# A change to a kernel

A Trainium2 kernel in raw Bass. Each change is traced through the code before it is run; then its result is given, and at the end why.

## The inputs

From the reference program:

~~~python
kernel_name = 'mk_gnn_ffn_d1_gnn_r32_d356f4'
~~~

The reference program's inputs, by name, type and shape:

~~~text
x: float32 [10000, 512]
src: int32 [10000]
dst: int32 [10000]
L0_gnn_W_self: float32 [3, 512, 512]
L0_gnn_W_neigh: float32 [3, 512, 512]
L0_gnn_b: float32 [3, 512]
L0_ffn_Wg: float32 [512, 8]
L0_ffn_W1: float32 [8, 512, 64]
L0_ffn_b1: float32 [8, 64]
L0_ffn_W2: float32 [8, 64, 512]
L0_ffn_b2: float32 [8, 512]
L0_ffn_ln_g: float32 [512]
L0_ffn_ln_b: float32 [512]
L0_ffn_out_g: float32 [512]
L0_ffn_out_b: float32 [512]
~~~

## The kernel

This version passes the check below. Parts that the changes do not touch are left out, as marked.

~~~python
from contextlib import ExitStack
import concourse.bass as bass
from concourse import mybir
ALU = mybir.AluOpType
ACT = mybir.ActivationFunctionType
AX = mybir.AxisListType
F32 = mybir.dt.float32
F16 = mybir.dt.float16
I32 = mybir.dt.int32
U32 = mybir.dt.uint32
P = 128
N = 10000
E = 10000
D = 512
KC = D // P
LAYERS = 3
EXPERTS = 8
HIDDEN = 64
EPT = P - 1
T = -(-E // EPT)
TN = -(-N // P)
# ... lines 22 to 28 stand in the diff
CARRY = 2.0 ** 14
WUP = 2.0 ** 12
LN_UP = 2.0 ** 10
H_UP = 2.0 ** 14
FF_UP = 2.0 ** 13
Y_LN, Y_H = 2.0 ** 8, 2.0 ** 13
ROOT_D = 22.63
class Tile:
    def __init__(self, U, j, k, run=0):
        self.U, self.j, self.k, self.run = U, j, k, run
# ... lines 39 to 46 left out
    def slot(self, ring):
        return self.k % ring
    def landed(self, ring):
        before = self.run * ((T + ring - 1 - self.k % ring) // ring)
        return 16 * (self.j * (self.U // ring) + self.k // ring + 1 + before)
def run_steps(eng, U, tiles, stages, begin, end, run=0):
    offs = [o for o, _ in stages]
    first = U if min(offs) >= 0 else U * (-(-(2 - min(offs)) // U))
    last = first + (tiles - 1 - max(max(offs), 0) - first) // U * U
    lo, hi = max(first, -(-begin // U) * U), min(last, end // U * U)
    def step(j, k, peeled):
        for off, f in stages:
            if not peeled or 0 <= k + off < tiles:
                f(Tile(U, j, k + off, run))
    if hi - lo < 2 * U:
        lo = hi = end
    for t in range(begin, lo):
        step(0, t, True)
    if lo < hi:
        with eng.Fori(lo // U, hi // U) as j:
            for k in range(U):
                step(j, k, False)
    for t in range(hi, end):
        step(0, t, True)
# ... lines 71 to 76 stand in the diff
def hold(eng, done, *waits):
    for _, n in waits:
        if not isinstance(n, int):
            eng.lower_val(n)
    eng.wait_ge(done, 1)
    for sem, n in waits:
        if not (isinstance(n, int) and n <= 0):
            eng.wait_ge(sem, n)
# ... lines 85 to 88 left out
        self.s2 = [sem(f"p0_s2{i}") for i in range(2)]
# ... lines 90 to 99 left out
        self.yhi = sem("p0_yhi")
        self.ylo = sem("p0_ylo")
        self.sp = sem("p0_own")
        self.sev = sem("p0_self")
# ... lines 104 to 110 left out
        self.s2 = [sem(f"s2{i}") for i in range(2)]
# ... lines 112 to 115 left out
        self.smat = sem("smat")
# ... lines 117 to 130 left out
        self.yhi = sem("yhi")
        self.ylo = sem("ylo")
        self.sp = sem("own")
        self.sev = sem("self")
# ... lines 135 to 181 left out
def build(nc, x, src, dst, W_self, W_neigh, b, Wg, W1, b1, W2, b2, ln_g, ln_b, out_g, out_b, out):
    with ExitStack() as ctx:
# ... lines 184 to 187 left out
        def sem(name):
            return ctx.enter_context(nc.semaphore(name))
# ... lines 190 to 194 left out
        info = dram("node_info", [N, 2], F32)
        table = dram("slot_table", [SLOTS, 2], F32)
        NAMES = ["n0", "s0", "n1", "s1", "n2", "s2", "w1", "w2"]
        WT = {n: sb(f"w_{n}", [P, 2, KC, D], F16) for n in NAMES}
        wg16 = sb("wg16", [P, KC, 2 * EXPERTS], F16)
        b2s = sb("b2s", [3 * EXPERTS, D], F16)
        raw = sb("raw", [P, 2, KC, D])
        sq = sb("sq", [P, KC, D])
        ups = sb("ups", [P, 16])
        downs = sb("downs", [P, 16])
        nrm = sb("nrm", [P, 16])
        cmax = sb("cmax", [P, 16])
        bias = sb("bias", [P, LAYERS, D])
        b1b = sb("b1b", [P, D])
        ogb = sb("ogb", [P, D])
        obb = sb("obb", [P, D])
        wgr = sb("wgr", [P, KC, EXPERTS])
        wgs = sb("wgs", [P, KC, EXPERTS])
        bgb = sb("bgb", [P, EXPERTS])
        b2r = sb("b2r", [3 * EXPERTS, D])
        b2h = sq[0:3 * EXPERTS, 3, 0:D // 2].bitcast(F16)
        sqb2 = sb("sqb2", [EXPERTS, D])
        rowmask = sb("rowmask", [3 * EXPERTS, 1])
        gcol = sb("gcol", [P, KC])
        bcol = sb("bcol", [P, KC])
        bmat = sb("bmat", [P, KC, P])
        small = sb("small", [P, 16])
        ones = sb("ones", [P, P])
        iden = sb("iden", [P, P])
        iden16 = sb("iden16", [P, P], F16)
        upper = sb("upper", [P, P])
        iota_i = sb("iota_i", [P, 3 * P], I32)
        iota_row = sb("iota_row", [P, P])
        iota127 = sb("iota127", [P, P])
        edge_no = sb("edge_no", [P, EPT])
        node_no_i = sb("node_no_i", [NP_, NF], I32)
        node_no = sb("node_no", [NP_, NF])
        tile128 = sb("tile128", [P, 1])
        rowval = sb("rowval", [P, 1])
        halfpow = sb("halfpow", [P, 2])
        mhalf2 = sb("mhalf2", [P, 2])
        expo = sb("expo", [P, 1], U32)
# ... lines 237 to 247 left out
        X = [sb(f"X{i}", [P, D]) for i in range(2)]
# ... lines 249 to 251 left out
        HH = [sb(f"HH{i}", [P, 2, D], F16) for i in range(2)]
        HT = [sb(f"HT{i}", [P, 2, KC, P], F16) for i in range(2)]
# ... lines 254 to 266 left out
        c2row = sb("c2row", [2, P], F16)
        b1s = sb("b1s", [2, D], F16)
        b1h = sq[0:2, 3, 0:D // 2].bitcast(F16)
        psA = [ps(f"psA{i}", [P, D]) for i in range(2)]
        psT = [ps(f"psT{i}", [P, 2, KC, P], F16) for i in range(2)]
        psY = [ps(f"psY{i}", [P, D]) for i in range(2)]
        psS = [ps(f"psS{i}", [P, D]) for i in range(2)]
        s_const = sem("s_const")
        s_constv = sem("s_constv")
        s_wload = [sem(f"s_wload{i}") for i in range(2)]
# ... lines 277 to 283 stand in the diff
        s_scale = sem("s_scale")
        s_whi = sem("s_whi")
        s_wlo = sem("s_wlo")
        s_bload = sem("s_bload")
        s_dv = sem("s_dv")
        s_pl = sem("s_pl")
        s_bm = sem("s_bm")
        s_ffb = sem("s_ffb")
        s_wgain = sem("s_wgain")
        s_epad = sem("s_epad")
        s_eload = sem("s_eload")
        s_tab = sem("s_tab")
        s_tabp = sem("s_tabp")
        s_infoz = sem("s_infoz")
        s_sc = [sem(f"s_scat{i}") for i in range(2)]
        s_nload = sem("s_nload")
        s_tload = sem("s_tload")
        s_tinit = sem("s_tinit")
        s_scat_in = sem("s_scat_in")
        s_scat_cp = sem("s_scat_cp")
        s_tables = sem("s_tables")
        def view(at, parts, n, dt=F32):
# ... lines 306 to 312 left out
        dstT = view(P * 18, P, 80, U32)
        infoT = view(P * 19, P, 160).rearrange("p (t two) -> p t two", two=2)
# ... lines 315 to 318 left out
        stot = view(P * 27, T, 1)
        smat = view(P * 28, T, NP_)
        iu = view(P * 29, T, 2 * T)
        NB = 0
        nI = view(NB, NP_, 2 * NF).rearrange("p (k two) -> p k two", two=2)
        nZ, nCZ, nR, nSL, nDG = (view(NB + P * (2 + i), NP_, NF) for i in range(5))
        Fj = view(NB + P * 7, NP_, T)
        S1 = view(NB + P * 8, NP_, T)
        slotT = view(P * 9, P, 80, U32)
        ndT = view(P * 10, P, 160).rearrange("p (t two) -> p t two", two=2)
        tI = view(P * 12, T, 2 * P).rearrange("p (k two) -> p k two", two=2)
        tA = view(P * 14, T, P)
        tB = view(P * 15, T, P)
# ... lines 332 to 335 left out
        C = {n: i for i, n in enumerate(NAMES)}
        CG, CB = 8, 9
        FINAL = 10
        NPREP = 10
        ctx.enter_context(nc.allow_non_contiguous_dma(reason="the layernorm's gain and bias, as columns"))
        block = ctx.enter_context(nc.Block())
        EX_ = EXPERTS
# ... lines 343 to 354 left out
        FH = [rawf[:, D * (2 + i):D * (3 + i)].bitcast(F16).rearrange("p (a n) -> p a n", a=2) for i in range(2)]
# ... lines 356 to 373 left out
        def products(eng, acc, lhs, w, stop=True):
            n = 0
            for c in range(KC):
                for a, bpart in ((0, 0), (0, 1), (1, 0)):
                    mm = eng.matmul(acc, lhs[:, a, c, :], w[:, bpart, c, :], start=(n == 0),
# ... lines 379 to 382 left out
        def _(sp):
# ... lines 384 to 390 left out
            sp.dma_start(info.rearrange("(p k) two -> p (k two)", p=NP_), zero).then_inc(s_tinit, 16)
            sp.dma_start(table.rearrange("(p k) two -> p k two", p=T), tinit).then_inc(s_tinit, 16)
            sp.dma_start(bcol[:, :], ln_b.rearrange("(c p) -> p c", p=P)).then_inc(s_bload, 16)
            sp.dma_start(gcol[:, :], ln_g.rearrange("(c p) -> p c", p=P)).then_inc(s_bload, 16)
            for l in range(LAYERS):
                sp.dma_start(bias[:, l, :], b[l, :].partition_broadcast(P)).then_inc(s_bload, 16)
            sp.dma_start(b1b[:, :], b1.rearrange("e h -> (e h)").partition_broadcast(P)).then_inc(s_bload, 16)
            sp.dma_start(ogb[:, :], out_g.partition_broadcast(P)).then_inc(s_bload, 16)
            sp.dma_start(obb[:, :], out_b.partition_broadcast(P)).then_inc(s_bload, 16)
# ... lines 400 to 406 stand in the diff
                to = raw[:, m % 2, :, :]
                if name == "w1":
                    for c in range(KC):
                        sp.dma_start(to[:, c, :].rearrange("p (e h) -> p e h", e=EX_),
                                     W1[:, c * P:(c + 1) * P, :].rearrange("e p h -> p e h")).then_inc(s_wload[m % 2], 16)
                elif name == "w2":
                    w2f = W2.rearrange("e h d -> (e h) d")
                    for c in range(KC):
                        sp.dma_start(to[:, c, :], w2f[c * P:(c + 1) * P, :]).then_inc(s_wload[m % 2], 16)
                else:
# ... lines 417 to 422 stand in the diff
                rows = P if not (isinstance(t.t, int) and t.t == TN - 1) else NLAST
                sp.dma_start(X[t.slot(2)][0:rows, :], x[bass.ds(t.t * P, rows), :]).then_inc(s.x[t.slot(2)], 16)
            def store(t):
                rows = P if not (isinstance(t.t, int) and t.t == TN - 1) else NLAST
                sp.wait_ge(s.yhi, (t + 1).n)
                sp.wait_ge(s.ylo, (t + 1).n)
# ... lines 429 to 435 stand in the diff
                if l == 2:
                    for i in range(2):
                        sp.wait_ge(q.s2[i], 16 * ((T + 1 - i) // 2))
                def load_self(t, s=s, l=l):
                    after(sp, s.r, (t + -1).n)
                    sp.dma_start(Sl[t.slot(2)][:, :], Sd[l - 1][bass.ds(t.t * P, P), :]).then_inc(s.xs[t.slot(2)], 16)
                def store_self(t, s=s, l=l):
                    sp.wait_ge(s.sev, (t + 1).n)
# ... lines 444 to 456 left out
        def _(pool):
            node_limit = pool.alloc_register("node_limit")
            slot_limit = pool.alloc_register("slot_limit")
# ... lines 460 to 462 left out
            def link(ins):
                n[0] += 1
                ins.then_inc(s_pl, 1)
                pool.wait_ge(s_pl, n[0])
# ... lines 467 to 483 left out
            link(pool.memset(rowmask[:, :], 1.0))
            pool.memset(rowmask[0:1, :], 1.0).then_inc(s_const, 1)
            def columns(index, value, to, limit, rows, i, at, count, copied):
                pool.tensor_copy(cpI[i][0:rows, 0:count], index[0:rows, bass.ds(at, count)]).then_inc(s_scat_cp, 1)
                pool.tensor_copy(cpV[i][0:rows, 0:count, :], value[0:rows, bass.ds(at, count), :]
                                 ).then_inc(s_scat_cp, 1)
                hold(pool, s_const, (s_scat_cp, copied))
                for k in range(count):
# ... lines 492 to 528 stand in the diff
                U = 4
                last = ph[l - 1]
                tiles = TN if l == 1 else T
                for i in range(2):
                    pool.wait_ge(last.ys[i], (2 if l == 3 else 1) * 16 * ((tiles + 1 - i) // 2))
                    if l == 1:
                        pool.wait_ge(last.s2[i], 16 * ((tiles + 1 - i) // 2))
# ... lines 536 to 581 left out
            def own(t):
                return Tile(t.U, t.j, t.k)
# ... lines 584 to 610 left out
            def put_out(t):
# ... lines 612 to 617 left out
                pool.indirect_dma_start(out[:, :], bass.IndirectOffsetOnAxis(ap=idx[2][i][:, 0:1], axis=0),
                                        OUT[i], None, bounds_check=node_limit, oob_is_err=False
                                        ).then_inc(f3.out[i], 16)
            run_tiles(pool, 8, T, [(3, rs_of), (4, norm), (-4, zr_of), (-1, hs_of), (-5, put_out), (7, gather),
                                   (5, by_node), (1, xob)], 2)
            for i in range(2):
# ... lines 624 to 631 stand in the diff
                after(act, s_cn, m)
# ... lines 633 to 645 stand in the diff
                act.wait_ge(s.rr, (t + 1).n)
                after(act, s.tr, (t + -1).n)
                act.activation(HH[i][:, 0, :], R[i][:, :], ACT.Copy, scale=LN_UP).then_inc(s.hhi, 1)
            def yhi(t, l):
                i = t.slot(2)
                s = ph[l]
                act.wait_ge(s.y, (t + 1).n)
                if not (isinstance(t.t, int) and t.t < 2):
# ... lines 654 to 660 stand in the diff
                if isinstance(t.t, int) and t.t == T - 1:
                    return
                act.wait_ge(s.agg, (t + 1).n)
                o = nxt.slot(GRING)
                act.wait_ge(s.g[o], nxt.landed(GRING))
                act.activation(G[o][0:1, 0:D], psA[0 if l == 3 else i][0:1, :], ACT.Copy, scale=1.0 / CARRY
# ... lines 667 to 691 left out
            def own(t):
                return Tile(t.U, t.j, t.k)
# ... lines 694 to 740 left out
        def _(dve):
            n = [0]
            def link(ins):
                n[0] += 1
                ins.then_inc(s_dv, 1)
                dve.wait_ge(s_dv, n[0])
# ... lines 747 to 761 left out
            def scales(c, k):
                dve.wait_ge(s_nrm, k)
                if c == C["w1"]:
                    link(dve.tensor_reduce(small[:, 2:3], b1b[:, :], AX.X, ALU.max, apply_absolute_value=True))
                    link(dve.tensor_scalar(nrm[:, c:c + 1], small[:, 2:3], 1.0 / 32, nrm[:, c:c + 1], ALU.mult, ALU.max))
                bits = nrm[:, c:c + 1].bitcast(U32)
                link(dve.tensor_scalar(expo[:, :], bits, 0x7F800000, None, ALU.bitwise_and))
                link(dve.tensor_scalar(downs[:, c:c + 1], expo[:, :].bitcast(F32), 0.5 / WUP, None, ALU.mult))
                link(dve.tensor_scalar(ups[:, c:c + 1].bitcast(U32), expo[:, :], 0x7F800000, None, ALU.bitwise_xor))
                return dve.tensor_scalar(ups[:, c:c + 1], ups[:, c:c + 1], WUP, None, ALU.mult)
# ... lines 772 to 804 left out
            link(dve.memset(infoT[:, 79:80, :], 0.0))
            link(dve.tensor_copy(colT[:, :], psA[1][:, 0:T]))
            link(dve.tensor_copy(infoT[:, 0:T, 0], psA[1][:, T:2 * T]))
            link(dve.tensor_copy(infoT[:, 0:T, 1], psA[1][:, 2 * T:3 * T]))
            link(dve.tensor_copy(dstT[:, 0:T], psA[1][:, 3 * T:4 * T]))
            dve.tensor_copy(srcT[:, :], psA[1][:, 4 * T:5 * T]).then_inc(s_scat_in, 1)
            dve.wait_ge(s_bload, 16 * 12)
# ... lines 812 to 890 stand in the diff
                dve.wait_ge(s.x[i], t.landed(2))
                after(dve, s.rr, (t + -1).n)
                dve.bn_stats(st6[:, :], X[i][:, :]).then_inc(s.r, 1)
                hold(dve, s_const, (s.r, (t + 1).n))
# ... lines 895 to 897 left out
                dve.tensor_scalar(ssm[:, i:i + 1], mv[:, i, 1:2], LN_EPS, None, ALU.add).then_inc(s.ss, 1)
            def norm0(t):
# ... lines 900 to 909 left out
            def turn(t, l):
                s = ph[l]
                i = t.slot(2)
                dve.wait_ge(s.tr, (t + 1).n)
                after(dve, s.sp, (t + -1).n)
                dve.tensor_copy(HT[i][:, :, :, :], psT[i][:, :, :, :]).then_inc(s.ht, 1)
            def ylo(t, l):
                s = ph[l]
                i = t.slot(2)
                dve.wait_ge(s.yhi, (t + 1).n)
                k = Y_LN / (WUP * LN_UP) if l == 0 else Y_H / (WUP * H_UP)
                dve.scalar_tensor_tensor(YB[i][:, D:2 * D], psY[i][:, :], k, YB[i][:, 0:D], ALU.mult, ALU.subtract
                                         ).then_inc(s.ylo, 1)
            def sev(t, l):
                s = ph[l]
                i = t.slot(2)
                dve.wait_ge(s.sp, (t + 1).n)
                if not (isinstance(t.t, int) and t.t < 2):
                    dve.wait_ge(s.s2[i], (t + -2).landed(2))
# ... lines 929 to 934 stand in the diff
                    dve.scalar_tensor_tensor(junk[0:NP_, c * T:(c + 1) * T], Fj, nR[:, at], S1, ALU.is_le, ALU.mult,
                                             accum_out=nSL[:, at]).then_inc(s_free, 1)
            def slots_by_node():
                dve.wait_ge(s_free, NF)
                link(dve.tensor_tensor(nSL, nSL, nR, ALU.add))
                link(dve.tensor_tensor(nSL, nSL, nZ, ALU.mult))
                link(dve.tensor_tensor(nSL, nSL, nI[:, :, 0], ALU.add))
                dve.tensor_scalar(nDG, nI[:, :, 1], 1.0, None, ALU.max).then_inc(s_tab, 1)
            def slots_turned():
                dve.wait_ge(s_tabp, 5)
                link(dve.tensor_copy(slotT[0:NF, :], psA[1][0:NF, 0:NP_]))
                link(dve.tensor_copy(ndT[0:NF, :, 0], psA[1][0:NF, NP_:2 * NP_]))
                dve.tensor_copy(ndT[0:NF, :, 1], psA[1][0:NF, 2 * NP_:3 * NP_]).then_inc(s_scat_in, 1)
            def slot_table_loaded():
                dve.wait_ge(s_tload, 16)
                link(dve.tensor_copy(tA, tI[:, :, 0]))
                dve.tensor_copy(tB, tI[:, :, 1]).then_inc(s_tab, 1)
            def tables():
                dve.wait_ge(s_tabp, 6)
                link(dve.tensor_copy(permf, psA[1][:, 0:T]))
                link(dve.tensor_copy(degf, psA[1][:, T:2 * T]))
                link(dve.tensor_copy(poutT[:, :], permf))
                link(dve.scalar_tensor_tensor(pinT[:, :], permf, float(N), permf, ALU.is_lt, ALU.mult))
                link(dve.reciprocal(invdeg[:, :], degf))
                for l in range(LAYERS):
                    c = C[f"n{l}"]
# ... lines 961 to 978 stand in the diff
                after(dve, s.agg, (t + (1 - GRING)).n)
                dve.tensor_scalar(Sm[i][:, :], iota_row[:, :], colT[:, bass.ds(t.t, 1)], rowval[:, 0:1],
                                  ALU.is_equal, ALU.mult).then_inc(s.smat, 1)
            def carry_lo(t, l):
                s = ph[l]
                i, o = t.slot(2), (t + 1).slot(GRING)
                if isinstance(t.t, int) and t.t == T - 1:
# ... lines 986 to 1025 left out
            def own(t):
                return Tile(t.U, t.j, t.k)
# ... lines 1028 to 1194 left out
        def _(pe):
            pe.wait_ge(s_const, 1)
            pe.wait_ge(s_constv, 1)
            def tp(o, i, rows):
                return pe.transpose(o, i, iden[0:rows, 0:rows])
            pe.wait_ge(s_tab, 1)
            tp(psA[1][0:1, 0:T], pm_col[:, 0:1], T).then_inc(s_tabp, 1)
            pe.wait_ge(s_tab, 2)
            tp(psA[1][0:T, 0:1], pm_row[0:1, 0:T], 1).then_inc(s_tabp, 1)
            pe.wait_ge(s_tab, 3)
            for k, a in enumerate((eCOL, eSLOT, eDEG, eDST, eSRC)):
# ... lines 1206 to 1221 stand in the diff
                    mm = pe.matmul(psA[0][:, :], ones[:, :], sq[:, c, :], start=(c == 0),
                                   stop=(c == KC - 1 and name != "w2"))
                if name == "w2":
# ... lines 1225 to 1240 stand in the diff
                pe.wait_ge(s.hhi, (t + 1).n)
                pe.wait_ge(s.hlo, (t + 1).n)
                after(pe, s.ht, (t + -1).n)
                for a in range(2):
                    for c in range(KC):
                        mm = pe.transpose(psT[i][:, a, c, :], HH[i][:, a, c * P:(c + 1) * P], iden16[:, :])
                mm.then_inc(s.tr, 1)
            def neigh(t, l):
                s = ph[l]
                i = t.slot(2)
                pe.wait_ge(s.ht, (t + 1).n)
                after(pe, s.ylo, (t + -1).n)
                products(pe, psY[i][:, :], HT[i], WT[f"n{l}"]).then_inc(s.y, 1)
            def own(t, l):
                s = ph[l]
# ... lines 1256 to 1272 stand in the diff
                g = t.slot(GRING)
                pe.wait_ge(s.g[g], t.landed(GRING))
                pe.wait_ge(s.smat, (t + 1).n)
                if isinstance(t.t, int) and t.t == 0:
# ... lines 1277 to 1287 left out
            def own(t):
                return Tile(t.U, t.j, t.k)
            def up(t):
# ... lines 1291 to 1297 left out
                mm = products(pe, psG[:, 0:EX_], HT[i], wg16.rearrange("p c (a e) -> p a c e", a=2))
                mm.then_inc(f3.pre, 1)
            def turn_h(t):
# ... lines 1301 to 1308 left out
                for a in range(2):
                    for c in range(KC):
                        mm = pe.transpose(psH[:, a, c, :], FH[i][:, a, c * P:(c + 1) * P], iden16[:, :])
                mm.then_inc(f3.th2, 1)
            def turn_x(t):
# ... lines 1314 to 1318 left out
                for a in range(2):
                    for c in range(KC):
                        mm = pe.transpose(psX[:, a, c, :], HH[i][:, a, c * P:(c + 1) * P], iden16[:, :])
# ... lines 1322 to 1351 left out
~~~

## The check

Each version is built for the chip and then run in the instruction-level simulator with its race detector on. The run must end, and the outputs must be finite and agree with the reference within bounds. A version can fail by a data race, a semaphore race, a deadlock, NaN or inf, wrong values, a read of memory that it has not written, or a refusal by the build. The simulator fills memory that was never written with NaN and refuses most reads of bytes that still belong to an earlier tile.

## Change 1, to the kernel above

~~~diff
--- before.py
+++ after.py
@@ -22,7 +22,14 @@
 NLAST = N - (TN - 1) * P
 NP_, NF = 80, N // 80
 SLOTS = T * P
-STEP_SLOTS, STEP_SCATTER, STEP_TABLES = 4, 34, 58
+N_FIRST = 2
+STEP_GATE = 26
+STEP_INFO = 12
+STEP_SLOTS = 16
+STEP_SCATTER = 44
+STEP_TABLES = 67
+def WSTEP(m):
+    return 2 + 4 * (m - N_FIRST)
 GRING = 4
 BIG = float(1 << 20)
 LN_EPS = 1e-5
@@ -71,6 +78,15 @@
 def run_tiles(eng, U, tiles, stages, run=0):
     offs = [o for o, _ in stages]
     run_steps(eng, U, tiles, stages, -max(max(offs), 0), tiles - min(min(offs), 0), run)
+def run_plan(eng, U, tiles, stages, jobs, windows=()):
+    offs = [o for o, _ in stages]
+    begin, end = -max(max(offs), 0), tiles - min(min(offs), 0)
+    cuts = sorted({begin, end} | {j[0] for j in jobs} | {e for w in windows for e in w[:2]})
+    for a, b in zip(cuts, cuts[1:]):
+        for at, f, arg in jobs:
+            if at == a:
+                f() if arg is None else f(arg)
+        run_steps(eng, U, tiles, stages + [(0, f) for x, y, f in windows if x <= a and b <= y], a, b)
 def after(eng, sem, n):
     if not (isinstance(n, int) and n <= 0):
         eng.wait_ge(sem, n)
@@ -277,7 +293,6 @@
         s_free = sem("s_free")
         s_sq = sem("s_sq")
         s_sqb = sem("s_sqb")
-        s_b1done = sem("s_b1done")
         s_cn = sem("s_cn")
         s_cmax = sem("s_cmax")
         s_nrm = sem("s_nrm")
@@ -400,7 +415,8 @@
             sp.dma_start(wgr[:, :, :], Wg.rearrange("(c p) e -> p c e", p=P)).then_inc(s_bload, 16)
             for i in range(3):
                 sp.dma_start(b2r[EX_ * i:EX_ * (i + 1), :], b2[:, :]).then_inc(s_bload, 16)
-            for m, name in enumerate(NAMES):
+            def load_weight(m):
+                name = NAMES[m]
                 if m >= 2:
                     sp.wait_ge(s_wlo, m - 1)
                     sp.wait_ge(s_whi, m - 1)
@@ -417,6 +433,8 @@
                     w, l = M_OF[name]
                     for c in range(KC):
                         sp.dma_start(to[:, c, :], w[l, c * P:(c + 1) * P, :]).then_inc(s_wload[m % 2], 16)
+            load_weight(0)
+            load_weight(1)
             s = ph[0]
             def load_x(t):
                 after(sp, s.rr, (t + -1).n)
@@ -429,7 +447,9 @@
                 sp.dma_start(Yd[0][bass.ds(t.t * P, rows), :], YB[t.slot(2)][0:rows, :]).then_inc(s.ys[t.slot(2)], 16)
                 sp.wait_ge(s.sev, (t + 1).n)
                 sp.dma_start(Sd0[bass.ds(t.t * P, rows), :], SB[t.slot(2)][0:rows, :]).then_inc(s.s2[t.slot(2)], 16)
-            run_tiles(sp, 2, TN, [(4, load_x), (0, store)])
+            run_plan(sp, 2, TN, [(4, load_x), (0, store)],
+                     [(-2, load_weight, 2), (-2, load_weight, 3)]
+                     + [(WSTEP(m - 1) + 1, load_weight, m) for m in range(4, len(NAMES))])
             for l in (1, 2):
                 s = ph[l]
                 q = ph[l - 1]
@@ -492,37 +512,47 @@
                     pool.indirect_dma_start(
                         to[:, :], bass.IndirectOffsetOnAxis(ap=cpI[i][0:rows, k:k + 1], axis=0),
                         cpV[i][0:rows, k, :], None, bounds_check=limit, oob_is_err=False).then_inc(s_sc[i], 16)
+            def largest_norm(m):
+                pool.wait_ge(s_cmax, m + 1)
+                pool.tensor_tensor(nrm[:, m:m + 1], cmax[:, m:m + 1], halfpow[:, 0:1], ALU.pow).then_inc(s_nrm, 1)
             pool.wait_ge(s_tinit, 32)
             pool.wait_ge(s_scat_in, 1)
-            for g in range(10):
+            for g in range(4):
                 if g >= 2:
                     pool.wait_ge(s_sc[g % 2], 128 * (g // 2))
                 columns(dstT, infoT, info, node_limit, P, g % 2, 8 * g, 8, 2 * (g + 1))
-                if g < NPREP - 1:
-                    pool.wait_ge(s_cmax, g + 1)
-                    pool.tensor_tensor(nrm[:, g:g + 1], cmax[:, g:g + 1], halfpow[:, 0:1], ALU.pow).then_inc(s_nrm, 1)
-            for i in range(2):
-                pool.wait_ge(s_sc[i], 640)
-            pool.dma_start(nI, info.rearrange("(p k) two -> p k two", p=NP_)).then_inc(s_nload, 16)
+                if g < N_FIRST:
+                    largest_norm(g)
             s = ph[0]
             def dev0(t):
                 pool.wait_ge(s.ss, (t + 1).n)
                 after(pool, s.rr, (t + -1).n)
                 pool.tensor_tensor(scl[:, t.slot(2):t.slot(2) + 1], ssm[:, t.slot(2):t.slot(2) + 1],
                                    halfpow[:, 1:2], ALU.pow).then_inc(s.sc, 1)
+            def info_columns(t):
+                i = t.slot(2)
+                pool.wait_ge(s_sc[i], (t + -2).landed(2) * 4 + 256)
+                columns(dstT, infoT, info, node_limit, P, i, t.t * 4 + 32, 4, t.t * 2 + 10)
+            def info_done():
+                for i in range(2):
+                    pool.wait_ge(s_sc[i], 640)
+                pool.dma_start(nI, info.rearrange("(p k) two -> p k two", p=NP_)).then_inc(s_nload, 16)
             def slot_columns(t):
                 g = t + -STEP_SCATTER
                 i = t.slot(2)
-                pool.wait_ge(s_sc[i], 640 if isinstance(g.t, int) and g.t < 2 else (g + -2).landed(2) * 4 + 640)
-                columns(slotT, ndT, table, slot_limit, NF, i, g.t * 4, 4, g.t * 2 + 22)
-            run_steps(pool, 2, TN, [(3, dev0)], -3, STEP_SCATTER)
-            pool.wait_ge(s_scat_in, 2)
-            run_steps(pool, 2, TN, [(3, dev0), (0, slot_columns)], STEP_SCATTER, STEP_SCATTER + 2)
-            run_steps(pool, 2, TN, [(3, dev0), (0, slot_columns)], STEP_SCATTER + 2, STEP_SCATTER + 20)
-            for i in range(2):
-                pool.wait_ge(s_sc[i], 1280)
-            pool.dma_start(tI, table.rearrange("(p k) two -> p k two", p=T)).then_inc(s_tload, 16)
-            run_steps(pool, 2, TN, [(3, dev0)], STEP_SCATTER + 20, TN)
+                pool.wait_ge(s_sc[i], (g + -2).landed(2) * 4 + 640)
+                columns(slotT, ndT, table, slot_limit, NF, i, g.t * 4, 4, g.t * 2 + 34)
+            def slot_columns_in():
+                pool.wait_ge(s_scat_in, 2)
+            def slot_columns_done():
+                for i in range(2):
+                    pool.wait_ge(s_sc[i], 1280)
+                pool.dma_start(tI, table.rearrange("(p k) two -> p k two", p=T)).then_inc(s_tload, 16)
+            run_plan(pool, 2, TN, [(3, dev0)],
+                     [(WSTEP(m) + 2, largest_norm, m) for m in range(N_FIRST, len(NAMES))]
+                     + [(STEP_GATE + 2, largest_norm, CG), (STEP_INFO, info_done, None),
+                        (STEP_SCATTER, slot_columns_in, None), (STEP_SCATTER + 20, slot_columns_done, None)],
+                     [(0, STEP_INFO, info_columns), (STEP_SCATTER, STEP_SCATTER + 20, slot_columns)])
             pool.wait_ge(s_tables, 1)
             for l in (1, 2, 3):
                 s = ph[l]
@@ -624,8 +654,9 @@
                 pool.wait_ge(f3.out[i], 16 * ((T + 1 - i) // 2))
         @block.scalar
         def _(act):
-            act.wait_ge(s_bload, 0 + 16 * 12)
-            for m, name in enumerate(NAMES):
+            act.wait_ge(s_bload, 16 * 12)
+            def squares(m):
+                name = NAMES[m]
                 act.wait_ge(s_wload[m % 2], 64 * (m // 2 + 1))
                 if name == "w1":
                     act.wait_ge(s_wgain, 1)
@@ -633,13 +664,18 @@
                 act.activation(sq[:, :, :], raw[:, m % 2, :, :], ACT.Square).then_inc(s_sq, 1)
                 if name == "w2":
                     act.activation(sqb2[:, :], b2r[0:EX_, :], ACT.Square).then_inc(s_sqb, 1)
+            def weight_hi(m):
                 act.wait_ge(s_scale, m + 1)
-                act.activation(WT[name][:, 0, :, :], raw[:, m % 2, :, :], ACT.Copy, scale=ups[:, m:m + 1]
+                act.activation(WT[NAMES[m]][:, 0, :, :], raw[:, m % 2, :, :], ACT.Copy, scale=ups[:, m:m + 1]
                                ).then_inc(s_whi, 1)
-            act.wait_ge(s_wgain, 2)
-            act.wait_ge(s_cn, 8)
-            act.activation(sq[:, 0, 0:KC * EX_].rearrange("p (c e) -> p c e", c=KC), wgs[:, :, :], ACT.Square
-                           ).then_inc(s_sq, 1)
+            def gate_squares():
+                act.wait_ge(s_wgain, 2)
+                act.wait_ge(s_cn, 8)
+                act.activation(sq[:, 0, 0:KC * EX_].rearrange("p (c e) -> p c e", c=KC), wgs[:, :, :], ACT.Square
+                               ).then_inc(s_sq, 1)
+            for m in range(N_FIRST):
+                squares(m)
+                weight_hi(m)
             s = ph[0]
             def hi0(t):
                 i = t.slot(2)
@@ -654,7 +690,10 @@
                     act.wait_ge(s.ys[i], (t + -2).landed(2))
                 k = Y_LN / (WUP * LN_UP) if l == 0 else Y_H / (WUP * H_UP)
                 act.activation(YB[i][:, 0:D], psY[i][:, :], ACT.Copy, scale=k).then_inc(s.yhi, 1)
-            run_tiles(act, 2, TN, [(2, hi0), (0, lambda t: yhi(t, 0))])
+            rest = range(N_FIRST, len(NAMES))
+            run_plan(act, 2, TN, [(2, hi0), (0, lambda t: yhi(t, 0))],
+                     [(WSTEP(m), squares, m) for m in rest] + [(WSTEP(m) + 3, weight_hi, m) for m in rest]
+                     + [(STEP_GATE, gate_squares, None)])
             def carry_hi(t, l):
                 s = ph[l]
                 i, nxt = t.slot(2), t + 1
@@ -812,79 +851,76 @@
             for c in range(KC):
                 link(dve.tensor_scalar(bmat[:, c, :], ones[:, :], bcol[:, c:c + 1], None, ALU.mult))
             dve.tensor_scalar(small[:, 0:1], ones[:, 0:1], 1.0, None, ALU.mult).then_inc(s_bm, 1)
-            for m, name in enumerate(NAMES):
-                w = raw[:, m % 2, :, :]
-                dve.wait_ge(s_wload[m % 2], 64 * (m // 2 + 1))
-                if name == "w1":
-                    dve.wait_ge(s_ffb, 1)
-                    dve.tensor_tensor(b1b[:, :], psA[1][:, :], b1b[:, :], ALU.add).then_inc(s_b1done, 1)
-                    dve.wait_ge(s_b1done, 1)
-                    dve.wait_ge(s_ffb, 2)
-                    link(dve.tensor_copy(bgb[:, :], psA[1][:, 0:EX_]))
-                    for c in range(KC):
-                        link(dve.tensor_scalar(w[:, c, :], w[:, c, :], gcol[:, c:c + 1], None, ALU.mult))
-                    dve.tensor_scalar(small[:, 0:1], ones[:, 0:1], 1.0, None, ALU.mult).then_inc(s_wgain, 1)
-                    for c in range(KC):
-                        link(dve.tensor_scalar(wgs[:, c, :], wgr[:, c, :], gcol[:, c:c + 1], None, ALU.mult))
-                    dve.tensor_scalar(small[:, 0:1], ones[:, 0:1], 1.0, None, ALU.mult).then_inc(s_wgain, 1)
+            def weight_norm(m):
                 dve.wait_ge(s_cn, m + 1)
                 link(dve.tensor_reduce(cmax[:, m:m + 1], psA[0][:, :], AX.X, ALU.max))
                 dve.tensor_scalar(cmax[:, m:m + 1], cmax[:, m:m + 1], 1e-30, None, ALU.max).then_inc(s_cmax, 1)
+            def weight_scale(m):
                 scales(m, m + 1).then_inc(s_scale, 1)
+            def weight_lo(m):
                 dve.wait_ge(s_scale, m + 1)
                 dve.wait_ge(s_whi, m + 1)
-                dve.scalar_tensor_tensor(WT[name][:, 1, :, :].rearrange("p c n -> p (c n)"),
-                                         w.rearrange("p c n -> p (c n)"), ups[:, m:m + 1],
-                                         WT[name][:, 0, :, :].rearrange("p c n -> p (c n)"),
+                parts = WT[NAMES[m]]
+                dve.scalar_tensor_tensor(parts[:, 1, :, :].rearrange("p c n -> p (c n)"),
+                                         raw[:, m % 2, :, :].rearrange("p c n -> p (c n)"), ups[:, m:m + 1],
+                                         parts[:, 0, :, :].rearrange("p c n -> p (c n)"),
                                          ALU.mult, ALU.subtract).then_inc(s_wlo, 1)
-            dve.wait_ge(s_cn, 9)
-            link(dve.tensor_reduce(cmax[:, CG:CG + 1], psA[0][:, 0:EX_], AX.X, ALU.max))
-            dve.tensor_scalar(cmax[:, CG:CG + 1], cmax[:, CG:CG + 1], 1e-30, None, ALU.max).then_inc(s_cmax, 1)
-            link(scales(CG, 9))
-            link(dve.tensor_scalar(wg16[:, :, 0:EX_], wgs[:, :, :], ups[:, CG:CG + 1], None, ALU.mult))
-            link(dve.scalar_tensor_tensor(wg16[:, :, EX_:2 * EX_], wgs[:, :, :], ups[:, CG:CG + 1],
-                                          wg16[:, :, 0:EX_], ALU.mult, ALU.subtract))
-            c1 = C["w1"]
-            link(dve.tensor_scalar(small[:, 3:4], nrm[:, c1:c1 + 1], ROOT_D, small[:, 2:3], ALU.mult, ALU.add))
-            link(dve.tensor_scalar(small[:, 3:4], small[:, 3:4], 1.0, None, ALU.max))
-            link(dve.tensor_scalar(expo[:, :], small[:, 3:4].bitcast(U32), 0x7F800000, None, ALU.bitwise_and))
-            link(dve.tensor_scalar(downs[:, CB:CB + 1], expo[:, :].bitcast(F32), 0.5 / FF_UP, None, ALU.mult))
-            link(dve.tensor_scalar(ups[:, CB:CB + 1].bitcast(U32), expo[:, :], 0x7F800000, None, ALU.bitwise_xor))
-            link(dve.tensor_scalar(ups[:, CB:CB + 1], ups[:, CB:CB + 1], FF_UP, None, ALU.mult))
-            link(dve.memset(c2row[:, :], CARRY))
-            link(dve.tensor_scalar(sq[0:2, 0, :], b1b[0:2, :], ups[0:2, c1:c1 + 1], LN_UP / CARRY, ALU.mult, ALU.mult))
-            link(dve.tensor_copy(b1h, sq[0:2, 0, :]))
-            link(dve.tensor_tensor(sq[0:2, 1, :], sq[0:2, 0, :], b1h, ALU.subtract))
-            link(dve.tensor_scalar(sq[0:2, 2, :], b1h, iden[0:2, 0:1], None, ALU.mult))
-            link(dve.scalar_tensor_tensor(b1s[:, :], sq[0:2, 1, :], iden[0:2, 1:2], sq[0:2, 2, :], ALU.mult, ALU.add))
-            c2 = C["w2"]
-            link(dve.tensor_scalar(downs[:, FINAL:FINAL + 1], downs[:, CB:CB + 1], downs[:, c2:c2 + 1], None, ALU.mult))
-            link(dve.tensor_scalar(ups[:, CB:CB + 1], ups[:, CB:CB + 1], 0.5, None, ALU.mult))
-            for c in (CG, c1, C["s0"]):
-                link(dve.tensor_scalar(downs[:, c:c + 1], downs[:, c:c + 1], 1.0 / LN_UP, None, ALU.mult))
-            for name in ("s1", "s2"):
-                c = C[name]
-                link(dve.tensor_scalar(downs[:, c:c + 1], downs[:, c:c + 1], 1.0 / H_UP, None, ALU.mult))
-            link(dve.tensor_scalar(b2h, b2r[:, :], ups[0:24, c2:c2 + 1], None, ALU.mult))
-            lo24 = sq[0:24, 1, :]
-            hi24 = sq[0:24, 2, :]
-            link(dve.scalar_tensor_tensor(lo24, b2r[:, :], ups[0:24, c2:c2 + 1], b2h, ALU.mult, ALU.subtract))
-            link(dve.tensor_scalar(hi24, b2h, rowmask[:, 0:1], None, ALU.mult))
-            link(dve.tensor_scalar(small[0:24, 4:5], rowmask[:, 0:1], -1.0, 1.0, ALU.mult, ALU.add))
-            link(dve.scalar_tensor_tensor(b2s[:, :], lo24, small[0:24, 4:5], hi24, ALU.mult, ALU.add))
-            link(dve.tensor_scalar(smat, ones[0:T, 0:NP_], stot, None, ALU.mult))
-            link(dve.tensor_copy(iu[:, 0:T], iden[0:T, 0:T]))
-            link(dve.tensor_copy(iu[:, T:2 * T], upper[0:T, 0:T]))
-            dve.wait_ge(s_nload, 16)
-            link(dve.tensor_scalar(nZ, nI[:, :, 0], 0.0, None, ALU.is_equal))
-            link(dve.tensor_tensor_scan(nCZ, ones[0:NP_, 0:NF], nZ, 0.0, ALU.mult, ALU.add))
-            dve.tensor_copy(small[0:NP_, 5:6], nCZ[:, NF - 1:NF]).then_inc(s_tab, 1)
-            dve.wait_ge(s_tabp, 4)
-            link(dve.tensor_copy(small[0:NP_, 6:7], psA[1][0:NP_, 0:1]))
-            link(dve.tensor_scalar(S1, psA[1][0:NP_, 1:1 + T], 1.0, None, ALU.add))
-            link(dve.tensor_tensor(Fj, iota127[0:NP_, 0:T], psA[1][0:NP_, 1 + T:1 + 2 * T], ALU.subtract))
-            link(dve.tensor_tensor(nR, nCZ, nZ, ALU.subtract))
-            link(dve.tensor_scalar(nR, nR, small[0:NP_, 6:7], None, ALU.add))
+            def gain():
+                m = C["w1"]
+                w = raw[:, m % 2, :, :]
+                dve.wait_ge(s_wload[m % 2], 64 * (m // 2 + 1))
+                dve.wait_ge(s_ffb, 2)
+                link(dve.tensor_tensor(b1b[:, :], psA[1][:, :], b1b[:, :], ALU.add))
+                link(dve.tensor_copy(bgb[:, :], psA[0][:, 0:EX_]))
+                for c in range(KC):
+                    link(dve.tensor_scalar(w[:, c, :], w[:, c, :], gcol[:, c:c + 1], None, ALU.mult))
+                dve.tensor_scalar(small[:, 0:1], ones[:, 0:1], 1.0, None, ALU.mult).then_inc(s_wgain, 1)
+                for c in range(KC):
+                    link(dve.tensor_scalar(wgs[:, c, :], wgr[:, c, :], gcol[:, c:c + 1], None, ALU.mult))
+                dve.tensor_scalar(small[:, 0:1], ones[:, 0:1], 1.0, None, ALU.mult).then_inc(s_wgain, 1)
+            def gate_norm():
+                dve.wait_ge(s_cn, 9)
+                link(dve.tensor_reduce(cmax[:, CG:CG + 1], psA[0][:, 0:EX_], AX.X, ALU.max))
+                dve.tensor_scalar(cmax[:, CG:CG + 1], cmax[:, CG:CG + 1], 1e-30, None, ALU.max).then_inc(s_cmax, 1)
+            def gate_parts():
+                link(scales(CG, 9))
+                link(dve.tensor_scalar(wg16[:, :, 0:EX_], wgs[:, :, :], ups[:, CG:CG + 1], None, ALU.mult))
+                link(dve.scalar_tensor_tensor(wg16[:, :, EX_:2 * EX_], wgs[:, :, :], ups[:, CG:CG + 1],
+                                              wg16[:, :, 0:EX_], ALU.mult, ALU.subtract))
+                c1 = C["w1"]
+                link(dve.tensor_scalar(small[:, 3:4], nrm[:, c1:c1 + 1], ROOT_D, small[:, 2:3], ALU.mult, ALU.add))
+                link(dve.tensor_scalar(small[:, 3:4], small[:, 3:4], 1.0, None, ALU.max))
+                link(dve.tensor_scalar(expo[:, :], small[:, 3:4].bitcast(U32), 0x7F800000, None, ALU.bitwise_and))
+                link(dve.tensor_scalar(downs[:, CB:CB + 1], expo[:, :].bitcast(F32), 0.5 / FF_UP, None, ALU.mult))
+                link(dve.tensor_scalar(ups[:, CB:CB + 1].bitcast(U32), expo[:, :], 0x7F800000, None, ALU.bitwise_xor))
+                link(dve.tensor_scalar(ups[:, CB:CB + 1], ups[:, CB:CB + 1], FF_UP, None, ALU.mult))
+                link(dve.memset(c2row[:, :], CARRY))
+                link(dve.tensor_scalar(sq[0:2, 0, :], b1b[0:2, :], ups[0:2, c1:c1 + 1], LN_UP / CARRY, ALU.mult, ALU.mult))
+                link(dve.tensor_copy(b1h, sq[0:2, 0, :]))
+                link(dve.tensor_tensor(sq[0:2, 1, :], sq[0:2, 0, :], b1h, ALU.subtract))
+                link(dve.tensor_scalar(sq[0:2, 2, :], b1h, iden[0:2, 0:1], None, ALU.mult))
+                link(dve.scalar_tensor_tensor(b1s[:, :], sq[0:2, 1, :], iden[0:2, 1:2], sq[0:2, 2, :], ALU.mult, ALU.add))
+                c2 = C["w2"]
+                link(dve.tensor_scalar(downs[:, FINAL:FINAL + 1], downs[:, CB:CB + 1], downs[:, c2:c2 + 1], None, ALU.mult))
+                link(dve.tensor_scalar(ups[:, CB:CB + 1], ups[:, CB:CB + 1], 0.5, None, ALU.mult))
+                for c in (CG, c1):
+                    link(dve.tensor_scalar(downs[:, c:c + 1], downs[:, c:c + 1], 1.0 / LN_UP, None, ALU.mult))
+                for name in ("s1", "s2"):
+                    c = C[name]
+                    link(dve.tensor_scalar(downs[:, c:c + 1], downs[:, c:c + 1], 1.0 / H_UP, None, ALU.mult))
+                link(dve.tensor_scalar(b2h, b2r[:, :], ups[0:24, c2:c2 + 1], None, ALU.mult))
+                lo24 = sq[0:24, 1, :]
+                hi24 = sq[0:24, 2, :]
+                link(dve.scalar_tensor_tensor(lo24, b2r[:, :], ups[0:24, c2:c2 + 1], b2h, ALU.mult, ALU.subtract))
+                link(dve.tensor_scalar(hi24, b2h, rowmask[:, 0:1], None, ALU.mult))
+                link(dve.tensor_scalar(small[0:24, 4:5], rowmask[:, 0:1], -1.0, 1.0, ALU.mult, ALU.add))
+                link(dve.scalar_tensor_tensor(b2s[:, :], lo24, small[0:24, 4:5], hi24, ALU.mult, ALU.add))
+            for m in range(N_FIRST):
+                weight_norm(m)
+                weight_scale(m)
+                weight_lo(m)
+            c = C["s0"]
+            link(dve.tensor_scalar(downs[:, c:c + 1], downs[:, c:c + 1], 1.0 / LN_UP, None, ALU.mult))
             s = ph[0]
             def stats0(t):
                 i = t.slot(2)
@@ -929,6 +965,21 @@
                 c = C[f"s{l}"]
                 dve.scalar_tensor_tensor(SB[i][:, :], psS[i][:, :], downs[:, c:c + 1], bias[:, l, :],
                                          ALU.mult, ALU.add).then_inc(s.sev, 1)
+            def unplaced_nodes():
+                link(dve.tensor_scalar(smat, ones[0:T, 0:NP_], stot, None, ALU.mult))
+                link(dve.tensor_copy(iu[:, 0:T], iden[0:T, 0:T]))
+                link(dve.tensor_copy(iu[:, T:2 * T], upper[0:T, 0:T]))
+                dve.wait_ge(s_nload, 16)
+                link(dve.tensor_scalar(nZ, nI[:, :, 0], 0.0, None, ALU.is_equal))
+                link(dve.tensor_tensor_scan(nCZ, ones[0:NP_, 0:NF], nZ, 0.0, ALU.mult, ALU.add))
+                dve.tensor_copy(small[0:NP_, 5:6], nCZ[:, NF - 1:NF]).then_inc(s_tab, 1)
+            def node_ranks():
+                dve.wait_ge(s_tabp, 4)
+                link(dve.tensor_copy(small[0:NP_, 6:7], psA[1][0:NP_, 0:1]))
+                link(dve.tensor_scalar(S1, psA[1][0:NP_, 1:1 + T], 1.0, None, ALU.add))
+                link(dve.tensor_tensor(Fj, iota127[0:NP_, 0:T], psA[1][0:NP_, 1 + T:1 + 2 * T], ALU.subtract))
+                link(dve.tensor_tensor(nR, nCZ, nZ, ALU.subtract))
+                link(dve.tensor_scalar(nR, nR, small[0:NP_, 6:7], None, ALU.add))
             def free_slots(t):
                 for c in range(5):
                     at = bass.ds((t + -STEP_SLOTS).t * 5 + c, 1)
@@ -961,18 +1012,18 @@
                     link(dve.tensor_scalar(invs[:, l, :], invdeg[:, :], downs[:, c:c + 1],
                                            WUP / (Y_LN if l == 0 else Y_H), ALU.mult, ALU.mult))
                 dve.tensor_scalar(small[:, 0:1], ones[:, 0:1], 1.0, None, ALU.mult).then_inc(s_tables, 1)
-            rows0 = [(2, norm0), (0, lambda t: ylo(t, 0)), (1, lambda t: turn(t, 0)), (3, stats0),
-                     (0, lambda t: sev(t, 0))]
-            run_steps(dve, 2, TN, rows0, -3, STEP_SLOTS)
-            run_steps(dve, 2, TN, rows0 + [(0, free_slots)], STEP_SLOTS, STEP_SLOTS + NF // 5)
-            slots_by_node()
-            run_steps(dve, 2, TN, rows0, STEP_SLOTS + NF // 5, STEP_SCATTER - 1)
-            slots_turned()
-            run_steps(dve, 2, TN, rows0, STEP_SCATTER - 1, STEP_TABLES)
-            slot_table_loaded()
-            run_steps(dve, 2, TN, rows0, STEP_TABLES, STEP_TABLES + 2)
-            tables()
-            run_steps(dve, 2, TN, rows0, STEP_TABLES + 2, TN)
+            rest = range(N_FIRST, len(NAMES))
+            run_plan(dve, 2, TN,
+                     [(2, norm0), (0, lambda t: ylo(t, 0)), (1, lambda t: turn(t, 0)), (3, stats0),
+                      (0, lambda t: sev(t, 0))],
+                     [(WSTEP(m) + 2, weight_norm, m) for m in rest] + [(WSTEP(m) + 3, weight_scale, m) for m in rest]
+                     + [(WSTEP(m) + 4, weight_lo, m) for m in rest]
+                     + [(WSTEP(C["w1"]), gain, None), (STEP_GATE + 2, gate_norm, None),
+                        (STEP_GATE + 3, gate_parts, None), (STEP_SLOTS - 2, unplaced_nodes, None),
+                        (STEP_SLOTS, node_ranks, None), (STEP_SLOTS + NF // 5, slots_by_node, None),
+                        (STEP_SCATTER - 1, slots_turned, None), (STEP_TABLES, slot_table_loaded, None),
+                        (STEP_TABLES + 2, tables, None)],
+                     [(STEP_SLOTS, STEP_SLOTS + NF // 5, free_slots)])
             def one_hot(t, l):
                 s = ph[l]
                 i = t.slot(GRING)
@@ -1206,16 +1257,18 @@
                 mm = tp(psA[1][:, k * T:(k + 1) * T], a, T)
             mm.then_inc(s_tabp, 1)
             pe.wait_ge(s_bm, 1)
-            for m, name in enumerate(NAMES):
-                if name == "w1":
-                    pe.wait_ge(s_wload[m % 2], 64 * (m // 2 + 1))
-                    for c in range(KC):
-                        mm = pe.matmul(psA[1][:, :], bmat[:, c, :], raw[:, m % 2, c, :], start=(c == 0), stop=(c == KC - 1))
-                    mm.then_inc(s_ffb, 1)
-                    pe.wait_ge(s_b1done, 1)
-                    for c in range(KC):
-                        mm = pe.matmul(psA[1][:, 0:EX_], bmat[:, c, :], wgr[:, c, :], start=(c == 0), stop=(c == KC - 1))
-                    mm.then_inc(s_ffb, 1)
+            def bias_products():
+                m = C["w1"]
+                pe.wait_ge(s_wload[m % 2], 64 * (m // 2 + 1))
+                for c in range(KC):
+                    mm = pe.matmul(psA[1][:, :], bmat[:, c, :], raw[:, m % 2, c, :], start=(c == 0), stop=(c == KC - 1))
+                mm.then_inc(s_ffb, 1)
+                pe.wait_ge(s_cmax, m)
+                for c in range(KC):
+                    mm = pe.matmul(psA[0][:, 0:EX_], bmat[:, c, :], wgr[:, c, :], start=(c == 0), stop=(c == KC - 1))
+                mm.then_inc(s_ffb, 1)
+            def square_sums(m):
+                name = NAMES[m]
                 pe.wait_ge(s_sq, m + 1)
                 after(pe, s_cmax, m)
                 for c in range(KC):
@@ -1225,16 +1278,29 @@
                     pe.wait_ge(s_sqb, 1)
                     mm = pe.matmul(psA[0][:, :], ones[0:EX_, :], sqb2[:, :], start=False, stop=True)
                 mm.then_inc(s_cn, 1)
-            pe.wait_ge(s_sq, 9)
-            pe.wait_ge(s_cmax, 8)
-            for c in range(KC):
-                mm = pe.matmul(psA[0][:, 0:EX_], ones[:, :], sq[:, 0, EX_ * c:EX_ * (c + 1)], start=(c == 0),
-                               stop=(c == KC - 1))
-            mm.then_inc(s_cn, 1)
-            pe.wait_ge(s_tab, 4)
-            pe.matmul(psA[1][0:NP_, 0:1], upper[0:NP_, 0:NP_], small[0:NP_, 5:6], start=True, stop=True)
-            pe.matmul(psA[1][0:NP_, 1:1 + 2 * T], smat, iu, start=True, stop=True).then_inc(s_tabp, 1)
-            pe.wait_ge(s_wlo, 8)
+            def gate_sums():
+                pe.wait_ge(s_sq, 9)
+                pe.wait_ge(s_cmax, 8)
+                for c in range(KC):
+                    mm = pe.matmul(psA[0][:, 0:EX_], ones[:, :], sq[:, 0, EX_ * c:EX_ * (c + 1)], start=(c == 0),
+                                   stop=(c == KC - 1))
+                mm.then_inc(s_cn, 1)
+            def counts_before():
+                pe.wait_ge(s_tab, 4)
+                pe.matmul(psA[1][0:NP_, 0:1], upper[0:NP_, 0:NP_], small[0:NP_, 5:6], start=True, stop=True)
+                pe.matmul(psA[1][0:NP_, 1:1 + 2 * T], smat, iu, start=True, stop=True).then_inc(s_tabp, 1)
+            def turn_nodes():
+                pe.wait_ge(s_tab, 5)
+                for k, a in enumerate((nSL, node_no[:, :], nDG)):
+                    mm = tp(psA[1][0:NF, k * NP_:(k + 1) * NP_], a, NP_)
+                mm.then_inc(s_tabp, 1)
+            def turn_slots():
+                pe.wait_ge(s_tab, 6)
+                tp(psA[1][:, 0:T], tA, T)
+                tp(psA[1][:, T:2 * T], tB, T).then_inc(s_tabp, 1)
+            for m in range(N_FIRST):
+                square_sums(m)
+            pe.wait_ge(s_wlo, N_FIRST)
             def turn(t, l):
                 s = ph[l]
                 i = t.slot(2)
@@ -1256,17 +1322,13 @@
                 i = t.slot(2)
                 after(pe, s.sev, (t + -1).n)
                 products(pe, psS[i][:, :], HT[i], WT[f"s{l}"]).then_inc(s.sp, 1)
-            rows0 = [(0, lambda t: neigh(t, 0)), (1, lambda t: turn(t, 0)), (0, lambda t: own(t, 0))]
-            run_steps(pe, 2, TN, rows0, -1, STEP_SCATTER - 2)
-            pe.wait_ge(s_tab, 5)
-            for k, a in enumerate((nSL, node_no[:, :], nDG)):
-                mm = tp(psA[1][0:NF, k * NP_:(k + 1) * NP_], a, NP_)
-            mm.then_inc(s_tabp, 1)
-            run_steps(pe, 2, TN, rows0, STEP_SCATTER - 2, STEP_TABLES + 1)
-            pe.wait_ge(s_tab, 6)
-            tp(psA[1][:, 0:T], tA, T)
-            tp(psA[1][:, T:2 * T], tB, T).then_inc(s_tabp, 1)
-            run_steps(pe, 2, TN, rows0, STEP_TABLES + 1, TN)
+            run_plan(pe, 2, TN, [(0, lambda t: neigh(t, 0)), (1, lambda t: turn(t, 0)), (0, lambda t: own(t, 0))],
+                     [(WSTEP(m) + 1, square_sums, m) for m in range(N_FIRST, len(NAMES))]
+                     + [(WSTEP(C["w1"]) - 1, bias_products, None), (STEP_GATE + 1, gate_sums, None),
+                        (STEP_SLOTS - 1, counts_before, None), (STEP_SCATTER - 2, turn_nodes, None),
+                        (STEP_TABLES + 1, turn_slots, None)])
+            pe.wait_ge(s_wlo, len(NAMES))
+            pe.wait_ge(s_tables, 1)
             def aggregate(t, l):
                 s = ph[l]
                 i = t.slot(2)
~~~

### Trace

1. Hunks in order.
- Constants: `N_FIRST = 2`, `STEP_GATE = 26`, `STEP_INFO = 12`, `STEP_SLOTS = 16`, `STEP_SCATTER = 44`, `STEP_TABLES = 67`, `WSTEP(m)`.
- `run_plan`: cuts the step range, runs jobs at a cut, adds window stages.
- `s_b1done` removed.
- SP: `load_weight` jobs; `raw`, `s_wload`, `s_wlo`, `s_whi`.
- Pool: four column groups early, the rest as `info_columns`; `info_done`, `largest_norm`; `s_sc`, `s_scat_cp`, `s_nrm`, `s_nload`.
- ACT: `squares`, `weight_hi`, `gate_squares` jobs; `sq`, `WT`.
- DVE: weight, gain, gate and node work become jobs; `psA[0]`, `psA[1]`, `small`, `nrm`, `ups`, `downs`.
- PE: `bias_products` (second product moved to `psA[0]`), `square_sums`, `gate_sums`, `counts_before`, `turn_nodes`, `turn_slots`; final waits on `s_wlo` 8 and `s_tables`.

2. Constants. T = TN = 79, NF = 125. WSTEP for m = 2..7 is 2, 6, 10, 14, 18, 22. `free_slots` covers steps 16..40, 25 steps of 5 columns = 125. `slots_by_node` is at 41, `turn_nodes` at 42, `slots_turned` at 43, scatter at 44..63, `slot_table_loaded` at 67, `turn_slots` at 68, `tables` at 69. `run_plan` includes every job's step in the cuts, so no job is skipped. Short pieces are peeled by `if hi - lo < 2 * U`; a long one keeps even loop bounds. Each step runs once.

3. Pool counts. Four early groups give 8 copies and 2 x 8 x 16 = 256 on each `s_sc`. `info_columns(0)` waits 16*(-1+1)*4 + 256 = 256 and holds for `t.t * 2 + 10` = 10 copies, which matches. t = 2 waits 16*4 + 256 = 320, one group of four DMAs later. t = 11 starts at column 76 and ends at 80. Totals: 256 + 6*64 = 640, as `info_done` waits; copies 8 + 24 = 32, and the slot group begins at 34. Twenty slot steps end at 640 + 10*64 = 1280. Full completion counts are used, so the counts close.

4. Can the weight chain deadlock? For m = 2: load at SP step -2, `squares` at ACT 2, `square_sums` at PE 3, `weight_norm` at DVE 4, `largest_norm` at Pool 4, `weight_scale` at DVE 5, `weight_hi` at ACT 5, `weight_lo` at DVE 6. DVE reaching step 4 needs `dev0(5)` from Pool step 2, so Pool's wait at 4 blocks nothing earlier. SP `load_weight(4)` at step 7 needs `s_wlo` 3, given at DVE 6. The pattern repeats every four steps, and w1 adds `gain` at DVE 18, fed by PE 17 and SP 15. ACT `squares(6)` at 18 waits for `s_wgain` 1 from DVE 18. No cycle appears.

5. Are `raw` and `sq` reused too early? `load_weight(m)` waits for `s_wlo` and `s_whi` at m - 1, so part m - 2 is finished. `squares` keeps `after(act, s_cn, m)`, so PE has read the old `sq`. `gate_squares` waits `s_cn` 8, and `gate_parts` writes `sq` after `s_cn` 9. These close. Aliases behind `view` and `junk` are in left-out lines and are not judged.

6. `psA[0]`. `bias_products` writes it after `pe.wait_ge(s_cmax, m)` with m = 6, so norms 0..5 have been reduced. `gain` reads it after `s_ffb` 2. `square_sums(6)` overwrites it after `s_sq` 7, which follows `s_wgain` 1, after the linked copy into `bgb`. This bank closes.

7. `psA[1]`. Jobs touching it in the middle are:
- PE 15: `counts_before`, after `s_tab` 4, writes columns 0 to 158 on partitions 0..79, then increments `s_tabp` to 4.
- DVE 16: `node_ranks`, after `s_tabp` 4, reads `psA[1][0:NP_, 0:1]`, `psA[1][0:NP_, 1:1 + T]` and `psA[1][0:NP_, 1 + T:1 + 2 * T]`.
- PE 17: `bias_products` writes `psA[1][:, :]`, all 512 columns on 128 partitions.
- DVE 18: `gain` reads it.
Does anything make PE 17 wait for the reads at DVE 16?

8. The direct wait before the first bias matmul is `pe.wait_ge(s_wload[m % 2], 64 * (m // 2 + 1))`, 256 on `s_wload[0]`. That load is `load_weight(6)`, an SP job at `WSTEP(5) + 1` = 15. It waits `s_wlo` and `s_whi` at 5. `weight_lo(4)` is a DVE job at 10 + 4 = 14. SP's earlier steps, through `store(14)`, need `sev(14)` from DVE step 14. The load path therefore proves only DVE work up to step 14.

9. PE's own earlier tile waits, through step 16:
- `neigh(16)` waits `s.ht` 17, made by `turn(16)` on DVE, a stage of offset 1 at DVE step 15. Its `after(pe, s.ylo, (t + -1).n)` asks for 15.
- `turn(17)` waits `s.hhi` 18 and `s.hlo` 18. `hi0(17)` is ACT step 15, `norm0(17)` DVE step 15.
- `own(16)` waits `s.sev` for 15.
None reaches the DVE jobs at 16, which start only after every step-15 stage. The body of `norm0` is left out; this count takes `norm0(t)` to make tile t's low part, as its name and the offset of 2 suggest.

10. Could `s_cmax` order it? `pe.wait_ge(s_cmax, m)` stands after the four bias matmuls on `psA[1]`. Even its sixth increment, `weight_norm(5)` at DVE 14 + 2 = 16, comes before `node_ranks` in the job list, since the weight jobs are listed first and are taken in list order. The second product would not prove the reads done either.

11. In the old program, w1's two products and their DVE reads were finished before `s_tab` 4 was issued, so `psA[1]` had one user at a time. The new plan inserts the node counts (15, 16) directly before the bias product (17) with no return signal. PE may run from step 16 into 17 while DVE is still in `sev(15)`, the reduction or `node_ranks`. The Trainium skill's page on PSUM says that a TensorE write and a VectorE read of one bank and quadrant at once are a collision and give wrong data; bytes overlap here as well. The later read in `gain` is guarded by `s_ffb`, which does not protect the earlier one.

12. Remaining places. `turn_nodes` waits `s_tab` 5, after `gain` and all node reads; `turn_slots` waits `s_tab` 6, after `slots_turned`; aggregation waits `s_tables`. `downs` for s0 is divided once, before phase 0, and removed from the later loop. `small` columns 2, 3, 4, 5 and 6 are distinct. No second fault is found.

13. Ranking. The unordered pair on `psA[1]`, the PE write in `bias_products` against DVE reads in `node_ranks`, exists in the printed semaphores on every schedule, though an actual overlap depends on timing. A race detector that follows ordering should report it before wrong values reach an output. The forecast is a data race; the uncertainty lies in the hidden part of `norm0`.

Verdict before the run: it fails with a data race (chance of passing: 13 in 100).

### Result

The version failed with a data race.

~~~text
PsumBankConflict: PSUM bank conflict (core 0): PE WRITE(psA1) and the earlier DVE READ(psA1) both use PSUM bank 1, partitions 0-31, and nothing orders them: the earlier instruction is DVE instruction #241 and engine PE is only synchronized with DVE instructions through #232.
Prior Instruction I-5199 : DVE TensorTensor wait:S[s_dv]>=70 out=[dt.float32@area_set+896:[[12288, 80], [1, 79]]] in=[dt.float32@iota127_set:[[128, 80], [1, 79]], dt.float32@psA1_set+80:[[512, 80], [1, 79]]] op=AluOpType.subtract  update:S[s_dv]++1
Current Instruction I-10014 :  PE Matmult wait:S[s_wload0]>=256 out=[dt.float32@psA1_set:[[512, 128], [1, 512]]] in=[dt.float32@raw_set:[[4096, 128], [1, 512]], dt.float32@bmat_set:[[512, 128], [1, 128]]] start_tensor_calc=True stop_tensor_calc=False tile_size=(128, 128) tile_position=(0, 0) 
~~~

## Trying a fix

Step 7 found it. I-5199, the subtract into `Fj`, is the read in `node_ranks`; I-10014, waiting `S[s_wload0]>=256`, is the first matmul of `bias_products`. PE knows DVE only through #232, nine short of #241. A wait for `weight_scale(5)`, at DVE 17, supplies the order.

~~~diff
--- before.py
+++ after.py
@@ -1261,4 +1261,5 @@
                 m = C["w1"]
                 pe.wait_ge(s_wload[m % 2], 64 * (m // 2 + 1))
+                pe.wait_ge(s_scale, m)
                 for c in range(KC):
                     mm = pe.matmul(psA[1][:, :], bmat[:, c, :], raw[:, m % 2, c, :], start=(c == 0), stop=(c == KC - 1))
~~~

With m = 6, the sixth `s_scale` increment follows the linked reads of `node_ranks` on DVE. It needs `s_nrm` 6 from Pool 16 and tile work of PE 16, not PE 17, so no cycle appears. Increment seven needs `s_cn` 7, which PE gives after this wait. The remaining risk is a second fault the first hid, likely in left-out aliases such as `junk`. Chance of passing: 82 in 100.

The patched version passed the check.

The pass confirms that no reported fault remains; the patched version was not run on a chip. The patch cures the fault but orders more than needed. PE now also waits for DVE's stages of step 16, `largest_norm(5)` on Pool and `weight_scale(5)`, so `bias_products` loses its overlap with these. It makes `pe.wait_ge(s_cmax, m)` redundant. The forecast's alias risk in `junk` was a guess at left-out lines.

## Why change 1 failed

The deciding rule is in the message: two engines use the same bank and partitions, and nothing orders them. In the passing kernel both w1 products on `psA[1]` and their DVE reads came before the `s_tab` 4 increment that starts the node counts.

A run on a chip could go wrong when the two accesses overlap in time. The Trainium skill's PSUM page gives a collision error and wrong read data for a TensorE write against a VectorE read. A matmul that lands earlier would also replace the counts behind `S1` and `Fj`.

The trace in hindsight. Steps 7 to 10 decided it and hold: neither `s_wload[0]` at 256, the tile waits, nor `s_cmax` 6 reaches `node_ranks`. Step 9 rested on a guess about the partly omitted `norm0`; the message's limit on what PE knows of DVE settles that no hidden wait orders the read. Step 12 named no second fault, and the patched version, with only one wait added, passed.

To carry over. When serial setup work is split into per-engine jobs that share a PSUM bank, list the bank's users in their new order and check that each access is ordered after another engine's earlier accesses to the same bank and quadrant; a wait on the writer's own input or a guard on the later reader need not order them.
